# Larger prefetch slack for the X ring, with alternate blocks laid out in mirrored chunk order so that Y needs no slack

A Trainium2 kernel in raw Bass, reviewed for correctness before it was run.

## The reference

~~~python
import numpy as np
import jax
import jax.numpy as jnp
def _softmax(x, axis=-1):
    return jax.nn.softmax(x, axis=axis)
def _gelu(x):
    return jax.nn.gelu(x, approximate=True)
def _silu(x):
    return jax.nn.silu(x)
def _sigmoid(x):
    return jax.nn.sigmoid(x)
def _layernorm(x, axis=-1, eps=1e-05):
    m = jnp.mean(x, axis=axis, keepdims=True)
    v = jnp.var(x, axis=axis, keepdims=True)
    return (x - m) / jnp.sqrt(v + eps)
def _scatter_add(tgt, idx, src, axis=0):
    return tgt.at[idx].add(src)
def _segment_sum(src, seg, n):
    return jax.ops.segment_sum(src, seg, n)
kernel_name = 'mk_conv_seq_d2_conv_nchw16_r2_a29974'
def setup_inputs(seed: int=0):
    np.random.seed(seed)
    _w = jnp.asarray
    def _rec_inputs():
        import jax
        import jax.numpy as jnp
        _gk = jax.random.key(seed)
        x = -7.109e-05 + 0.9999 * jax.random.normal(jax.random.fold_in(_gk, 1), (1, 16, 1024, 1024), jnp.float32)
        return x
    x = _rec_inputs()
    def _L0_conv_setup():
        import jax, jax.numpy as jnp
        import numpy as np
        B, H, T, S = (1, 16, 1024, 1024)
        G, I = (1, 2)
        M = H // G
        key = jax.random.key(seed)
        ks = jax.random.split(key, 8)
        scale = 0.02
        return {'inputs': jax.random.normal(ks[0], (B, H, T, S), dtype=jnp.float32), 'w': jax.random.normal(ks[1], (G, M, M), dtype=jnp.float32) * scale, 'qw1': jax.random.normal(ks[2], (B, T, G, I, M), dtype=jnp.float32) * scale, 'qw2': jax.random.normal(ks[3], (B, T, G, I, M), dtype=jnp.float32) * scale, 'kw1': jax.random.normal(ks[4], (B, S, G, I, M), dtype=jnp.float32) * scale, 'kw2': jax.random.normal(ks[5], (B, S, G, I, M), dtype=jnp.float32) * scale, 'qdd': jax.random.normal(ks[6], (B, T, G, M), dtype=jnp.float32) * scale, 'kdd': jax.random.normal(ks[7], (B, S, G, M), dtype=jnp.float32) * scale}
    _L0_conv_all = _L0_conv_setup()
    _L0_conv_in = {k: v for k, v in _L0_conv_all.items() if k in ('w', 'qw1', 'qw2', 'kw1', 'kw2', 'qdd', 'kdd')}
    del _L0_conv_all
    def _L1_conv_setup():
        import jax, jax.numpy as jnp
        import numpy as np
        B, H, T, S = (1, 16, 1024, 1024)
        G, I = (1, 2)
        M = H // G
        key = jax.random.key(seed)
        ks = jax.random.split(key, 8)
        scale = 0.02
        return {'inputs': jax.random.normal(ks[0], (B, H, T, S), dtype=jnp.float32), 'w': jax.random.normal(ks[1], (G, M, M), dtype=jnp.float32) * scale, 'qw1': jax.random.normal(ks[2], (B, T, G, I, M), dtype=jnp.float32) * scale, 'qw2': jax.random.normal(ks[3], (B, T, G, I, M), dtype=jnp.float32) * scale, 'kw1': jax.random.normal(ks[4], (B, S, G, I, M), dtype=jnp.float32) * scale, 'kw2': jax.random.normal(ks[5], (B, S, G, I, M), dtype=jnp.float32) * scale, 'qdd': jax.random.normal(ks[6], (B, T, G, M), dtype=jnp.float32) * scale, 'kdd': jax.random.normal(ks[7], (B, S, G, M), dtype=jnp.float32) * scale}
    _L1_conv_all = _L1_conv_setup()
    _L1_conv_in = {k: v for k, v in _L1_conv_all.items() if k in ('w', 'qw1', 'qw2', 'kw1', 'kw2', 'qdd', 'kdd')}
    del _L1_conv_all
    return {'x': x, 'L0_conv_w': _L0_conv_in['w'], 'L0_conv_qw1': _L0_conv_in['qw1'], 'L0_conv_qw2': _L0_conv_in['qw2'], 'L0_conv_kw1': _L0_conv_in['kw1'], 'L0_conv_kw2': _L0_conv_in['kw2'], 'L0_conv_qdd': _L0_conv_in['qdd'], 'L0_conv_kdd': _L0_conv_in['kdd'], 'L1_conv_w': _L1_conv_in['w'], 'L1_conv_qw1': _L1_conv_in['qw1'], 'L1_conv_qw2': _L1_conv_in['qw2'], 'L1_conv_kw1': _L1_conv_in['kw1'], 'L1_conv_kw2': _L1_conv_in['kw2'], 'L1_conv_qdd': _L1_conv_in['qdd'], 'L1_conv_kdd': _L1_conv_in['kdd']}
def reference(x, L0_conv_w, L0_conv_qw1, L0_conv_qw2, L0_conv_kw1, L0_conv_kw2, L0_conv_qdd, L0_conv_kdd, L1_conv_w, L1_conv_qw1, L1_conv_qw2, L1_conv_kw1, L1_conv_kw2, L1_conv_qdd, L1_conv_kdd):
    import jax
    import jax.numpy as jnp
    def _L0_conv_ref(inputs, w, qw1, qw2, kw1, kw2, qdd, kdd):
        import jax, jax.numpy as jnp
        import numpy as np
        B, H, T, S = (1, 16, 1024, 1024)
        G, I = (1, 2)
        M = H // G
        b, h, t, s = inputs.shape
        x = inputs.reshape(b, G, h // G, t, s)
        wI = w + jnp.eye(w.shape[-1], dtype=w.dtype)
        ret = jnp.einsum('BGMTS,GMN->BGNTS', x, wI)
        hq = jnp.einsum('BGMTS,BTGIM->BGITS', x, qw1)
        ret = ret + jnp.einsum('BGITS,BTGIM->BGMTS', hq, qw2)
        hk = jnp.einsum('BGMTS,BSGIM->BGITS', x, kw1)
        ret = ret + jnp.einsum('BGITS,BSGIM->BGMTS', hk, kw2)
        ret = ret + x * qdd.transpose(0, 2, 3, 1)[:, :, :, :, None]
        ret = ret + x * kdd.transpose(0, 2, 3, 1)[:, :, :, None, :]
        return ret.reshape(b, h, t, s)
    def _L1_conv_ref(inputs, w, qw1, qw2, kw1, kw2, qdd, kdd):
        import jax, jax.numpy as jnp
        import numpy as np
        B, H, T, S = (1, 16, 1024, 1024)
        G, I = (1, 2)
        M = H // G
        b, h, t, s = inputs.shape
        x = inputs.reshape(b, G, h // G, t, s)
        wI = w + jnp.eye(w.shape[-1], dtype=w.dtype)
        ret = jnp.einsum('BGMTS,GMN->BGNTS', x, wI)
        hq = jnp.einsum('BGMTS,BTGIM->BGITS', x, qw1)
        ret = ret + jnp.einsum('BGITS,BTGIM->BGMTS', hq, qw2)
        hk = jnp.einsum('BGMTS,BSGIM->BGITS', x, kw1)
        ret = ret + jnp.einsum('BGITS,BSGIM->BGMTS', hk, kw2)
        ret = ret + x * qdd.transpose(0, 2, 3, 1)[:, :, :, :, None]
        ret = ret + x * kdd.transpose(0, 2, 3, 1)[:, :, :, None, :]
        return ret.reshape(b, h, t, s)
    def _gn(v, G=8, eps=1e-05):
        B_, C_, H_, W_ = v.shape
        g = v.reshape(B_, G, C_ // G, H_, W_)
        m = jnp.mean(g, axis=(2, 3, 4), keepdims=True)
        s = jnp.var(g, axis=(2, 3, 4), keepdims=True)
        return ((g - m) / jnp.sqrt(s + eps)).reshape(v.shape)
    def _ln_c(v, eps=1e-06):
        m = jnp.mean(v, axis=1, keepdims=True)
        s = jnp.var(v, axis=1, keepdims=True)
        return (v - m) / jnp.sqrt(s + eps)
    def _ln_t(v, eps=1e-05):
        m = jnp.mean(v, axis=-1, keepdims=True)
        s = jnp.var(v, axis=-1, keepdims=True)
        return (v - m) / jnp.sqrt(s + eps)
    def _to_tokens(v):
        B_, C_, H_, W_ = v.shape
        return v.reshape(B_, C_, H_ * W_).transpose(0, 2, 1)
    def _from_tokens(t, like):
        B_, C_, H_, W_ = like.shape
        return t.transpose(0, 2, 1).reshape(B_, C_, H_, W_)
    x = _L0_conv_ref(x, L0_conv_w, L0_conv_qw1, L0_conv_qw2, L0_conv_kw1, L0_conv_kw2, L0_conv_qdd, L0_conv_kdd)
    x = _L1_conv_ref(x, L1_conv_w, L1_conv_qw1, L1_conv_qw2, L1_conv_kw1, L1_conv_kw2, L1_conv_qdd, L1_conv_kdd)
    return x
_drawn_inputs = setup_inputs
def setup_inputs(seed=0):
    import zlib
    import numpy as np
    out = dict(_drawn_inputs(seed))
    spreads = {}
    factors = {'L0_conv_qw1': 8.0,
     'L0_conv_qw2': 8.0,
     'L0_conv_kw1': 8.0,
     'L0_conv_kw2': 8.0,
     'L0_conv_qdd': 2.851,
     'L0_conv_kdd': 2.847,
     'L1_conv_qw1': 8.0,
     'L1_conv_qw2': 8.0,
     'L1_conv_kw1': 8.0,
     'L1_conv_kw2': 8.0,
     'L1_conv_qdd': 2.851,
     'L1_conv_kdd': 2.847}
    for name, (base, spread) in spreads.items():
        noise = np.random.default_rng([zlib.crc32(name.encode()), seed]).standard_normal(out[name].shape)
        drawn = base * np.exp(spread * noise) if base else spread * noise
        out[name] = jnp.asarray(drawn.astype(out[name].dtype))
    for name, factor in factors.items():
        out[name] = (out[name] * factor).astype(out[name].dtype)
    return out
~~~

## The kernel before

This version passed the check below.

~~~python
import concourse.bass as bass
from concourse import mybir
from contextlib import ExitStack
P = 128
CH = 16
T, S = 1024, 1024
HALVES = 2
HALF = P // HALVES
PARTS = HALF // CH
EIGHTHS = HALVES * PARTS
COLS = S // EIGHTHS
WIDE = COLS // HALVES
ROWS = 128
BLOCKS = T // ROWS
RANK = 2
LAYERS = 2
PAIR = 2
PAIRS = ROWS // PAIR
CHUNK = 8
CHUNKS = ROWS // CHUNK
CHUNK2 = CHUNK // PAIR
SLACK = 3
NARROW = 4
GROUPS = WIDE // NARROW
INDEX = HALVES * NARROW
FEW = 4
QUADS = CHUNK // FEW
RING = 2
SLOTS = 4
OUT_SLOTS = 4
LAG = 2
SKEW = 2
QUARTERS = 4
QUARTER = COLS // QUARTERS
UNITS = QUARTERS * RANK
SIDE = COLS // 2
FIRST_ROWS = 32
PROD_FIRST = 2
PROD_OPS = 4
PROD_STORE = 11
RT0_FROM = 5
X_AT = (9, 11, 13)
WARM = 12
WHOLE_FIRST = 8
EXTRA = WHOLE_FIRST
PARAMS = 2 * RANK * CH + CH
DMA = 16
FLAT = CHUNK * COLS
BANK = 512
QUAD = FEW * COLS
COPIES = 3
ADDS = 2
def cross_conv_kernel(nc, x, first_rows, row_params, col_left, col_right0, col_right1, w, products, out):
    f32 = mybir.dt.float32
    ALU = mybir.AluOpType
    ACT = mybir.ActivationFunctionType
    ctx = ExitStack()
    with ctx:
        def sb(name, shape):
            return ctx.enter_context(nc.sbuf_tensor(name, shape, f32))
        def sem(name):
            return ctx.enter_context(nc.semaphore(name))
        ALL = PAIRS + SLACK * CHUNK2
        X = sb("X", [P, ALL, COLS, PAIR])
        Y = sb("Y", [P, ALL, COLS, PAIR])
        OUT = sb("OUT", [P, OUT_SLOTS, CHUNK2, COLS, PAIR])
        RT = sb("RT", [P, LAYERS, ROWS, CH])
        RS = sb("RS", [P, LAYERS, COLS, CH])
        WA = sb("WA", [P, SLOTS, BANK])
        WB = sb("WB", [P, SLOTS, BANK])
        PROD = sb("PROD", [P, LAYERS, RANK, CH, CH])
        QP = sb("QP", [P, LAYERS, PARAMS])
        ident = sb("ident", [P, P])
        mask = sb("mask", [P, PARTS])
        mask8 = sb("mask8", [P, EIGHTHS])
        delta = sb("delta", [P, CH])
        later = RT[:, 1].rearrange("q t n -> q (t n)")
        KL = later[:, 0:LAYERS * (RANK + 1) * COLS].rearrange("q (l i s) -> q l i s", l=LAYERS, i=RANK + 1)
        at = LAYERS * (RANK + 1) * COLS
        WI = later[:, at:at + LAYERS * CH].rearrange("q (l n) -> q l n", l=LAYERS)
        at += LAYERS * CH
        QF = later[:, at:at + PARAMS]
        at += PARAMS
        PF = later[:, at:at + RANK * CH * CH].rearrange("q (i c n) -> q i c n", i=RANK, c=CH)
        at += RANK * CH * CH
        sel = later[:, at:at + P]
        KR0 = OUT[0:EIGHTHS, :, :, :, :].rearrange("q a b c d -> q (a b c d)")[:, 0:RANK * COLS * CH]
        KR1 = [buf[:, PAIRS:ALL, :, :].rearrange("q a b c -> q (a b c)")[:, 0:RANK * SIDE * CH]
               .rearrange("q (i s n) -> q i s n", i=RANK, s=SIDE) for buf in (Y, X)]
        PAS = ctx.enter_context(nc.psum_tensor("PA", [P, RING * HALVES, BANK], f32))
        PA = [PAS[:, i] for i in range(RING * HALVES)]
        PBS = ctx.enter_context(nc.psum_tensor("PB", [P, RING * HALVES, BANK], f32))
        PB = [PBS[:, i] for i in range(RING * HALVES)]
        FILLED = PA + PB
        x_loaded = [sem(f"x_loaded{j}") for j in range(CHUNKS)]
        first_loaded = sem("first_loaded")
        left_loaded = sem("left_loaded")
        right_loaded = [sem(f"right_loaded{h}") for h in range(3)]
        q_loaded = sem("q_loaded")
        ident_step = sem("ident_step")
        ident_ready = sem("ident_ready")
        sel_ready = sem("sel_ready")
        mask_ready = sem("mask_ready")
        wi_ready = sem("wi_ready")
        base_ready = sem("base_ready")
        right_full = sem("right_full")
        unit_step = sem("unit_step")
        right_done = sem("right_done")
        rs1_done = sem("rs1_done")
        zeros_ready = sem("zeros_ready")
        warmed = sem("warmed")
        dve_step = sem("dve_step")
        prod_step = sem("prod_step")
        first_prod = sem("first_prod")
        first_stored = sem("first_stored")
        prod_ready = sem("prod_ready")
        prod_stored = sem("prod_stored")
        rt_first = sem("rt_first")
        rt_loaded = [sem(f"rt_loaded{l}") for l in range(LAYERS)]
        wa_ready = sem("wa_ready")
        wb_even = sem("wb_even")
        wb_odd = sem("wb_odd")
        a_full = sem("a_full")
        a_done = sem("a_done")
        b_full = sem("b_full")
        b_done = sem("b_done")
        stored = [sem(f"stored{n}") for n in range(OUT_SLOTS)]
        def first_groups(j):
            return j + min(j, WHOLE_FIRST)
        def t1_groups(k):
            return first_groups(0) if first(k) else (CHUNKS + GROUPS) * k + EXTRA
        def s2_groups(k):
            return (CHUNKS + GROUPS) * k + CHUNKS + EXTRA
        def s1_groups(k):
            return (GROUPS + CHUNKS) * k
        def t2_groups(k):
            return (GROUPS + CHUNKS) * k + GROUPS
        def t1_done(k):
            return COPIES * (CHUNKS + GROUPS) * k
        def s2_done(k):
            return COPIES * (CHUNKS + GROUPS) * k + COPIES * CHUNKS
        def s1_done(k):
            return ADDS * (GROUPS + CHUNKS) * k
        def t2_done(k):
            return ADDS * (GROUPS + CHUNKS) * k + ADDS * GROUPS
        def wb_made(groups):
            return groups // 2
        def even_made(groups):
            return groups // 2 + 1
        def pair_place(k):
            return SLACK * CHUNK2 * (k % 2)
        def pair_at(k, j):
            if j >= SLACK:
                return CHUNK2 * j
            return CHUNK2 * j + PAIRS * (k % 2)
        def t2_chunk(o):
            return (o + SLACK) % CHUNKS
        def first(k):
            return isinstance(k, int) and k == 0
        def block_of(buf, k):
            return buf[:, bass.ds(pair_place(k), PAIRS), :, :]
        def rows_of(buf, k, j):
            return buf[:, bass.ds(pair_at(k, j), CHUNK2), :, :]
        def by_quads(buf):
            return buf.rearrange("q (d j) s f -> q d (j s f)", j=HALVES)
        def mixed(quads, n):
            apart = QUAD // HALVES + (SIDE * PAIR if n == 0 else -SIDE * PAIR)
            return bass.AP(quads.tensor, quads.offset + n * SIDE * PAIR,
                           [list(quads.ap[0]), list(quads.ap[1]), [apart, HALVES], [1, SIDE * PAIR]])
        def row_of(buf, k, j, part, d, e, f):
            return rows_of(buf, k, j)[part, PAIR * d:PAIR * (d + 1), WIDE * e:WIDE * (e + 1), f]
        def column(buf, k, part, i, v):
            return mixed(by_quads(block_of(buf, k))[part], i)[:, :, :, PAIR * v:PAIR * (v + 1)]
        def column_in(bank, v):
            return bank.rearrange("q (d j e) -> q d j e", j=HALVES, e=INDEX)[:, :, :, PAIR * v:PAIR * (v + 1)]
        def row_in(bank, d, f):
            return bank.rearrange("q (d s f) -> q d s f", d=QUADS, f=PAIR)[:, d, :, f]
        def two(banks, slot):
            return banks[:, HALVES * (slot % RING):HALVES * (slot % RING + 1)]
        def spread_quarter(engine, dst, compact, ready):
            shape = [P, CHUNK, PARTS, CH]
            r = compact.unsqueeze(2).broadcast_to(shape)
            m = mask[:, :].unsqueeze(1).unsqueeze(3).broadcast_to(shape)
            engine.tensor_tensor(dst.rearrange("q (t a n) -> q t a n", t=CHUNK, a=PARTS), r, m, ALU.mult
                                 ).then_inc(ready, 1)
        def spread_whole(engine, dst, compact, ready):
            shape = [P, FEW, EIGHTHS, CH]
            r = compact.unsqueeze(2).broadcast_to(shape)
            m = mask8[:, :].unsqueeze(1).unsqueeze(3).broadcast_to(shape)
            engine.tensor_tensor(dst.rearrange("q (t p n) -> q t p n", t=FEW, p=EIGHTHS), r, m, ALU.mult
                                 ).then_inc(ready, 1)
        def s1_weights(engine, g, ready):
            spread_quarter(engine, WB[:, g % SLOTS], RS[:, 0, INDEX * g:INDEX * (g + 1)], ready)
        def t2_weights(engine, o, ready):
            row = CHUNK * t2_chunk(o)
            spread_quarter(engine, WB[:, o % SLOTS], RT[:, 1, row:row + CHUNK], ready)
        block = ctx.enter_context(nc.Block())
        @block.sync
        def _(sp):
            def load_x(k, j):
                sp.dma_start(rows_of(X, k, j).rearrange("q a s c -> q (a s c)"),
                             x[bass.ds(k * CHUNKS + j, 1)].rearrange("b q v -> (b q) v")).then_inc(x_loaded[j], DMA)
            def store(k, o):
                sp.dma_start(out[bass.ds(k * CHUNKS + t2_chunk(o), 1)].rearrange("b q v -> (b q) v"),
                             OUT[:, o % OUT_SLOTS].rearrange("q a s c -> q (a s c)")
                             ).then_inc(stored[o % OUT_SLOTS], DMA)
            def load_right(h, p):
                sp.dma_start(KR1[h][CH * p:CH * (p + 1)].rearrange("q i s n -> q (i s n)"),
                             col_right1[h, p:p + 1].broadcast_to([CH, RANK * SIDE * CH])
                             ).then_inc(right_loaded[1 + h], DMA)
            def load_q(step):
                sp.dma_start(QP[:, :, :].rearrange("q l v -> q (l v)"),
                             row_params[bass.ds(step, 1)].rearrange("b t v -> (b t) v")).then_inc(q_loaded, DMA)
            def store_products(place, src, signal):
                sp.dma_start(products[bass.ds(place, 1)].rearrange("b c t n -> (b t) c n"), src).then_inc(signal, DMA)
            def load_part(place, l, p, first_row, rows, signal):
                sp.dma_start(RT[CH * p:CH * (p + 1), l, first_row:first_row + rows].rearrange("q t n -> q (t n)"),
                             products[bass.ds(place, 1), :, first_row:first_row + rows]
                             .rearrange("b c t n -> (b c) (t n)")).then_inc(signal, DMA)
            def load_rows(place, l, first_row, rows, signal):
                for p in range(EIGHTHS):
                    load_part(place, l, p, first_row, rows, signal)
            def s_phase(k, more):
                sp.wait_ge(prod_stored, DMA * LAYERS * (k + 1))
                if first(k):
                    sp.wait_ge(right_done, UNITS)
                    sp.wait_ge(rs1_done, len(KR1))
                else:
                    sp.wait_ge(wb_even, CHUNKS * (k - 1) + CHUNKS)
                    sp.wait_ge(wb_odd, CHUNKS * (k - 1) + CHUNKS)
                sp.wait_ge(wa_ready, s2_groups(k))
                for g in range(GROUPS):
                    rt1, rt0 = g < EIGHTHS, more and RT0_FROM <= g < RT0_FROM + EIGHTHS
                    slack = more and g in X_AT
                    if g and (rt1 or rt0 or slack):
                        sp.wait_ge(b_done, s1_done(k) + ADDS * g)
                    elif not g and not first(k):
                        sp.wait_ge(b_done, t2_done(k - 1) + ADDS * CHUNKS)
                    if rt1:
                        load_part(LAYERS * k + 1, 1, g, 0, ROWS, rt_loaded[1])
                    if rt0:
                        load_part(LAYERS * k, 0, g - RT0_FROM, 0, ROWS, rt_loaded[0])
                    if slack:
                        load_x(k + 1, X_AT.index(g))
            def t_phase(k, more, params):
                for o in range(CHUNKS):
                    sp.wait_ge(b_done, t2_done(k) + ADDS * (o + 1))
                    store(k, o)
                    if more and o + SLACK < CHUNKS:
                        load_x(k + 1, o + SLACK)
                    if more and o == PROD_STORE:
                        sp.wait_ge(prod_ready, LAYERS * (k + 2))
                        for l in range(LAYERS):
                            store_products(LAYERS * (k + 1) + l, PROD[:, l, 0], prod_stored)
                        if params:
                            load_q(k + 2)
            sp.dma_start(QF, first_rows).then_inc(first_loaded, DMA)
            sp.dma_start(KR0, col_right0).then_inc(right_loaded[0], DMA)
            sp.dma_start(KL.rearrange("q l i s -> q (l i s)"), col_left).then_inc(left_loaded, DMA)
            sp.dma_start(WI.rearrange("q l n -> q (l n)"),
                         w.unsqueeze(0).broadcast_to([EIGHTHS, CH, LAYERS * CH])).then_inc(left_loaded, DMA)
            load_x(0, 0)
            sp.wait_ge(first_prod, 1)
            store_products(BLOCKS * LAYERS, PF[:, 0], first_stored)
            load_x(0, 1)
            sp.wait_ge(first_stored, DMA)
            load_rows(BLOCKS * LAYERS, 0, 0, FIRST_ROWS, rt_first)
            load_x(0, 2)
            load_rows(BLOCKS * LAYERS, 0, FIRST_ROWS, ROWS - FIRST_ROWS, rt_loaded[0])
            load_q(0)
            pieces = [(h, p) for h in range(len(KR1)) for p in range(EIGHTHS)]
            for j in range(SLACK, CHUNKS):
                load_x(0, j)
                for h, p in pieces[2 * (j - SLACK):2 * (j - SLACK) + 2]:
                    load_right(h, p)
            sp.wait_ge(prod_ready, LAYERS)
            for l in range(LAYERS):
                store_products(l, PROD[:, l, 0], prod_stored)
            load_q(1)
            s_phase(0, True)
            t_phase(0, True, True)
            with sp.Fori(1, BLOCKS - 2) as k:
                s_phase(k, True)
                t_phase(k, True, True)
            s_phase(BLOCKS - 2, True)
            t_phase(BLOCKS - 2, True, False)
            s_phase(BLOCKS - 1, False)
            t_phase(BLOCKS - 1, False, False)
            for slot in stored:
                sp.wait_ge(slot, DMA * BLOCKS * CHUNKS // OUT_SLOTS)
        @block.gpsimd
        def _(pool):
            def t1_matrices(k, j):
                pool.wait_ge(rt_loaded[0], DMA * EIGHTHS * (k + 1))
                pool.wait_ge(a_full, t1_groups(k) + j - SLOTS + 1)
                spread_quarter(nc.gpsimd, WA[:, j % SLOTS], RT[:, 0, CHUNK * j:CHUNK * (j + 1)], wa_ready)
            def s2_matrices(k, g):
                pool.wait_ge(a_full, s2_groups(k) + g - SLOTS + 1)
                spread_quarter(nc.gpsimd, WA[:, g % SLOTS], RS[:, 1, INDEX * g:INDEX * (g + 1)], wa_ready)
            def s1_matrices(k, g):
                if not (first(k) and g < SLOTS):
                    pool.wait_ge(b_full, s1_groups(k) + g - SLOTS + 1)
                s1_weights(nc.gpsimd, g, wb_odd)
            def t2_matrices(k, o):
                pool.wait_ge(rt_loaded[1], DMA * EIGHTHS * (k + 1))
                pool.wait_ge(b_full, t2_groups(k) + o - SLOTS + 1)
                t2_weights(nc.gpsimd, o, wb_odd)
            def s_phase(k, more):
                for step in range(GROUPS + LAG):
                    ahead = step + SLOTS
                    if step % 2 and step < GROUPS:
                        if ahead < GROUPS:
                            s1_matrices(k, ahead)
                        else:
                            t2_matrices(k, ahead - GROUPS)
                    ahead = step - LAG + SLOTS
                    if step >= LAG:
                        if ahead < GROUPS:
                            s2_matrices(k, ahead)
                        elif more:
                            t1_matrices(k + 1, ahead - GROUPS)
            def t_phase(k, more):
                for o in range(CHUNKS):
                    ahead = o + SLOTS
                    if o % 2 and ahead < CHUNKS:
                        t2_matrices(k, ahead)
                    elif o % 2 and more:
                        s1_matrices(k + 1, ahead - CHUNKS)
                    if more:
                        if ahead < CHUNKS:
                            t1_matrices(k + 1, ahead)
                        else:
                            s2_matrices(k + 1, ahead - CHUNKS)
            nc.gpsimd.memset(ident[:, :], 0.0).then_inc(ident_step, 1)
            nc.gpsimd.memset(sel, 0.0).then_inc(ident_step, 1)
            pool.wait_ge(ident_step, 2)
            nc.gpsimd.affine_select(out=ident[:, :], in_=ident[:, :], compare_op=ALU.not_equal, fill=1.0,
                                    base=0, pattern=[[-1, P]], channel_multiplier=1).then_inc(ident_ready, 1)
            nc.gpsimd.affine_select(out=sel, in_=sel, compare_op=ALU.not_equal, fill=1.0,
                                    base=0, pattern=[[-1, EIGHTHS], [0, CH]], channel_multiplier=1
                                    ).then_inc(sel_ready, 1)
            pool.wait_ge(mask_ready, 3)
            pool.wait_ge(rt_first, DMA * EIGHTHS)
            pool.wait_ge(warmed, 1)
            for j in range(CHUNKS):
                if CHUNK * j >= FIRST_ROWS:
                    pool.wait_ge(rt_loaded[0], DMA * EIGHTHS)
                for n in range(first_groups(j), first_groups(j + 1)):
                    if n >= SLOTS:
                        pool.wait_ge(a_full, n - SLOTS + 1)
                    if j < WHOLE_FIRST:
                        row = FEW * n
                        spread_whole(nc.gpsimd, WA[:, n % SLOTS], RT[:, 0, row:row + FEW], wa_ready)
                    else:
                        spread_quarter(nc.gpsimd, WA[:, n % SLOTS], RT[:, 0, CHUNK * j:CHUNK * (j + 1)], wa_ready)
            pool.wait_ge(right_done, UNITS)
            pool.wait_ge(rs1_done, len(KR1))
            for g in range(SLOTS):
                if g % 2:
                    s1_matrices(0, g)
                s2_matrices(0, g)
            s_phase(0, True)
            t_phase(0, True)
            with pool.Fori(1, BLOCKS - 1) as k:
                s_phase(k, True)
                t_phase(k, True)
            s_phase(BLOCKS - 1, False)
            t_phase(BLOCKS - 1, False)
        @block.scalar
        def _(act):
            def copy(dst, src):
                nc.scalar.activation(dst, src, ACT.Copy).then_inc(a_done, 1)
            def three_copies(dst, src):
                lower, upper = slice(0, HALF), slice(HALF, P)
                copy(dst[0], src[0])
                copy(dst[1][lower], src[1][upper])
                copy(dst[1][upper], src[1][lower])
            def first_t1_copies(j):
                act.wait_ge(a_full, first_groups(j + 1))
                three_copies([mixed(by_quads(rows_of(Y, 0, j)), i) for i in range(HALVES)],
                             [mixed(two(PAS, j), i) for i in range(HALVES)])
            def t1_copies(k, j):
                act.wait_ge(a_full, first_groups(j + 1) if first(k) else t1_groups(k) + j + 1)
                rows = by_quads(rows_of(Y, k, j)).rearrange("q d (j e s) -> q j e d s", j=HALVES, e=PAIR)
                sums = two(PAS, j).rearrange("q e (d j s) -> q j e d s", d=QUADS, j=HALVES)
                three_copies([rows[:, j] for j in range(HALVES)], [sums[:, j] for j in range(HALVES)])
            def s2_copies(k, g):
                act.wait_ge(a_full, s2_groups(k) + g + 1)
                at = NARROW * g
                columns = by_quads(block_of(X, k)).rearrange("q d (j i s) -> q j i d s", j=HALVES, i=HALVES)
                sums = two(PAS, g).rearrange("q i (d j s) -> q j i d s", j=HALVES, s=INDEX)
                three_copies([columns[:, j, :, :, INDEX * g:INDEX * (g + 1)] for j in range(HALVES)],
                             [sums[:, j] for j in range(HALVES)])
            def base(l):
                for n in range(CH):
                    nc.scalar.activation(RS[:, l, :, n:n + 1].rearrange("q s n -> q (s n)"), KL[:, l, RANK], ACT.Identity,
                                         bias=WI[:, l, n:n + 1], scale=delta[:, n:n + 1]).then_inc(base_ready, 1)
            def block_copies(k, more):
                for g in range(GROUPS):
                    s2_copies(k, g)
                if more:
                    for j in range(CHUNKS):
                        t1_copies(k + 1, j)
            act.wait_ge(wi_ready, LAYERS)
            for l in range(LAYERS):
                base(l)
            for j in range(WHOLE_FIRST):
                first_t1_copies(j)
            for j in range(WHOLE_FIRST, CHUNKS):
                t1_copies(0, j)
            block_copies(0, True)
            with act.Fori(1, BLOCKS - 1) as k:
                block_copies(k, True)
            block_copies(BLOCKS - 1, False)
        @block.vector
        def _(dve):
            step = [0]
            def chained(instruction):
                step[0] += 1
                instruction.then_inc(dve_step, 1)
                dve.wait_ge(dve_step, step[0])
            def masks():
                dve.wait_ge(ident_ready, 1)
                by = ident[:, :].rearrange("q (p c) -> q p c", c=CH)
                nc.vector.tensor_reduce(mask8[:, :], by, mybir.AxisListType.X, ALU.add).then_inc(mask_ready, 1)
                nc.vector.tensor_reduce(delta[:, :], by.rearrange("q p c -> q c p"), mybir.AxisListType.X, ALU.add
                                        ).then_inc(mask_ready, 1)
                dve.wait_ge(mask_ready, 2)
                nc.vector.tensor_tensor(mask[:, :], mask8[:, 0:PARTS], mask8[:, PARTS:EIGHTHS], ALU.add
                                        ).then_inc(mask_ready, 1)
                dve.wait_ge(mask_ready, 3)
            def first_matrices():
                dve.wait_ge(first_loaded, DMA)
                shape = [P, CH, CH]
                q1, q2 = ([QF[:, (RANK * j + i) * CH:(RANK * j + i + 1) * CH] for i in range(RANK)]
                          for j in range(2))
                for i in range(RANK):
                    chained(nc.vector.tensor_tensor(PF[:, i], q1[i].unsqueeze(2).broadcast_to(shape),
                                                    q2[i].unsqueeze(1).broadcast_to(shape), ALU.mult))
                chained(nc.vector.tensor_tensor(PF[:, 0], PF[:, 0], PF[:, 1], ALU.add))
                diagonal = PF[:, 0].rearrange("t c n -> t (c n)")[:, 0:CH * CH:CH + 1]
                nc.vector.tensor_tensor(diagonal, diagonal, QF[:, 2 * RANK * CH:PARAMS], ALU.add
                                        ).then_inc(first_prod, 1)
            def product_op(number, l, n):
                shape = [P, CH, CH]
                prod = PROD[:, l]
                before = (RANK + 1) * (LAYERS * number + l)
                if l == 0 and n == 0:
                    dve.wait_ge(q_loaded, DMA * (number + 1))
                    if not first(number):
                        dve.wait_ge(prod_stored, DMA * LAYERS * number)
                if n < RANK:
                    q1, q2 = (QP[:, l, (RANK * j + n) * CH:(RANK * j + n + 1) * CH] for j in range(2))
                    nc.vector.tensor_tensor(prod[:, n], q1.unsqueeze(2).broadcast_to(shape),
                                            q2.unsqueeze(1).broadcast_to(shape), ALU.mult).then_inc(prod_step, 1)
                elif n == RANK:
                    dve.wait_ge(prod_step, before + RANK)
                    nc.vector.tensor_tensor(prod[:, 0], prod[:, 0], prod[:, 1], ALU.add).then_inc(prod_step, 1)
                else:
                    dve.wait_ge(prod_step, before + RANK + 1)
                    diagonal = prod[:, 0].rearrange("t c n -> t (c n)")[:, 0:CH * CH:CH + 1]
                    nc.vector.tensor_tensor(diagonal, diagonal, QP[:, l, 2 * RANK * CH:PARAMS], ALU.add
                                            ).then_inc(prod_ready, 1)
            def unit_place(u):
                part, i = u // RANK, u % RANK
                return FILLED[u].rearrange("q (s n) -> q s n", n=CH), slice(QUARTER * part, QUARTER * (part + 1)), i
            def unit_product(u):
                bank, part, i = unit_place(u)
                dve.wait_ge(right_full, u + 1)
                nc.vector.tensor_tensor(bank, bank, KL[:, 0, i, part].unsqueeze(2).broadcast_to([P, QUARTER, CH]),
                                        ALU.mult).then_inc(unit_step, 1)
            def unit_sum(u):
                bank, part, i = unit_place(u)
                dve.wait_ge(unit_step, u + 1)
                dve.wait_ge(base_ready, CH)
                dve.wait_ge(right_done, u)
                at = RS[:, 0, part, :]
                nc.vector.tensor_tensor(at, bank, at, ALU.add).then_inc(right_done, 1)
            def columns_of_layer1(h):
                shape = [P, SIDE, CH]
                part = slice(SIDE * h, SIDE * (h + 1))
                dve.wait_ge(right_loaded[1 + h], DMA * EIGHTHS)
                for i in range(RANK):
                    chained(nc.vector.tensor_tensor(KR1[h][:, i], KL[:, 1, i, part].unsqueeze(2).broadcast_to(shape),
                                                    KR1[h][:, i], ALU.mult))
                chained(nc.vector.tensor_tensor(KR1[h][:, 0], KR1[h][:, 0], KR1[h][:, 1], ALU.add))
                dve.wait_ge(base_ready, LAYERS * CH)
                nc.vector.tensor_tensor(RS[:, 1, part, :], KR1[h][:, 0], RS[:, 1, part, :], ALU.add
                                        ).then_inc(rs1_done, 1)
            def add_columns(k, g):
                dve.wait_ge(b_full, s1_groups(k) + g + 1)
                for i in range(HALVES):
                    at = mixed(by_quads(block_of(Y, k)), i)[:, :, :, INDEX * g:INDEX * (g + 1)]
                    sums = two(PBS, g)[:, i].rearrange("q (d j s) -> q d j s", j=HALVES, s=INDEX)
                    nc.vector.tensor_tensor(at, sums, at, ALU.add).then_inc(b_done, 1)
            def add_rows(k, o):
                if not (first(k) and o < OUT_SLOTS):
                    dve.wait_ge(stored[o % OUT_SLOTS], DMA * (CHUNKS // OUT_SLOTS * k + o // OUT_SLOTS))
                results = by_quads(OUT[:, o % OUT_SLOTS]).rearrange("q d (j e s) -> q e d j s", j=HALVES, e=PAIR)
                for e in range(PAIR):
                    sums = two(PBS, o)[:, e].rearrange("q (d j s) -> q d j s", d=QUADS, j=HALVES)
                    nc.vector.tensor_tensor(results[:, e], sums, mixed(by_quads(rows_of(X, k, t2_chunk(o))), e), ALU.add
                                            ).then_inc(b_done, 1)
            def s_phase(k):
                dve.wait_ge(a_done, s2_done(k))
                for g in range(GROUPS):
                    add_columns(k, g)
                    ahead = g + SLOTS
                    if g % 2 == 0 and ahead < GROUPS:
                        s1_weights(nc.vector, ahead, wb_even)
                    elif g % 2 == 0:
                        dve.wait_ge(rt_loaded[1], DMA * EIGHTHS * (k + 1))
                        t2_weights(nc.vector, ahead - GROUPS, wb_even)
            def t_phase(k, more):
                dve.wait_ge(a_done, t1_done(k + 1))
                for o in range(CHUNKS):
                    dve.wait_ge(b_full, t2_groups(k) + o + 1)
                    ahead = o + SLOTS
                    if o % 2 == 0 and ahead < CHUNKS:
                        t2_weights(nc.vector, ahead, wb_even)
                    elif o % 2 == 0 and more:
                        s1_weights(nc.vector, ahead - CHUNKS, wb_even)
                    add_rows(k, o)
                    n = o - PROD_FIRST
                    if more and 0 <= n < LAYERS * PROD_OPS:
                        product_op(k + 1, n // PROD_OPS, n % PROD_OPS)
            nc.vector.memset(WA[:, 0, 0:2 * P], 0.0).then_inc(zeros_ready, 1)
            masks()
            first_matrices()
            dve.wait_ge(left_loaded, 2 * DMA)
            for l in range(LAYERS):
                nc.vector.tensor_tensor(WI[:, l, :], WI[:, l, :], delta[:, :], ALU.add).then_inc(wi_ready, 1)
            for u in range(RING * HALVES):
                unit_product(u)
            for u in range(UNITS):
                unit_sum(u)
                if RING * HALVES + u < UNITS:
                    unit_product(RING * HALVES + u)
            dve.wait_ge(right_done, UNITS)
            for g in range(0, SLOTS, 2):
                s1_weights(nc.vector, g, wb_even)
            columns_of_layer1(0)
            for n in range(LAYERS * PROD_OPS):
                product_op(0, n // PROD_OPS, n % PROD_OPS)
            columns_of_layer1(1)
            s_phase(0)
            t_phase(0, True)
            with dve.Fori(1, BLOCKS - 1) as k:
                s_phase(k)
                t_phase(k, True)
            s_phase(BLOCKS - 1)
            t_phase(BLOCKS - 1, False)
        @block.tensor
        def _(pe):
            def part(h):
                return slice(HALF * h, HALF * (h + 1))
            def matrix(weights, h, i):
                return weights[part(h), HALF * i:HALF * (i + 1)]
            def fill(u):
                nc.tensor.matmul(FILLED[u], sel[0:EIGHTHS], KR0[:, BANK * u:BANK * (u + 1)],
                                 start=True, stop=True).then_inc(right_full, 1)
            def warm_up():
                pe.wait_ge(zeros_ready, 1)
                for turn in range(WARM):
                    last = nc.tensor.matmul(PB[RING * HALVES - 1][:, 0:P], WA[:, 0, 0:P], WA[:, 0, P:2 * P],
                                            start=True, stop=True)
                last.then_inc(warmed, 1)
            def first_t1(j):
                pe.wait_ge(x_loaded[j], DMA)
                if j >= RING:
                    pe.wait_ge(a_done, COPIES * (j - RING + 1))
                else:
                    pe.wait_ge(right_done, HALVES * (j + 1))
                for d in range(QUADS):
                    n = first_groups(j) + d
                    pe.wait_ge(wa_ready, n + 1)
                    for r in range(FEW):
                        e, f = r // PAIR, r % PAIR
                        bank = two(PAS, j)[:, d].rearrange("q (j e s f) -> q e f j s", j=HALVES, e=PAIR, f=PAIR)
                        last = nc.tensor.matmul(bank[:, e, f], WA[:, n % SLOTS, P * r:P * (r + 1)],
                                                row_of(X, 0, j, slice(0, P), d, e, f), start=True, stop=True)
                    last.then_inc(a_full, 1)
            def rows_pass(weights, banks, buf, k, j):
                for turn in range(CHUNK // PAIR):
                    d, f = turn // PAIR, turn % PAIR
                    for h in range(HALVES):
                        for e in range(PAIR):
                            last = nc.tensor.matmul(row_in(banks[part(h ^ e), e], d, f),
                                                    matrix(weights, h, FEW * d + PAIR * e + f),
                                                    row_of(buf, k, j, part(h), d, e, f), start=True, stop=True)
                return last
            def columns_pass(weights, banks, buf, k, g):
                for turn in range(NARROW):
                    for h in range(HALVES):
                        for i in range(HALVES):
                            v = turn ^ (SKEW * i)
                            last = nc.tensor.matmul(column_in(banks[part(h ^ i), i], v), matrix(weights, h, NARROW * i + v),
                                                    column(buf, k, part(h), i, NARROW * g + v), start=True, stop=True)
                return last
            def t1(k, j):
                pe.wait_ge(x_loaded[j], DMA * (k + 1))
                n = t1_groups(k) + j if k else first_groups(j)
                pe.wait_ge(wa_ready, n + 1)
                pe.wait_ge(a_done, t1_done(k) + COPIES * (j - RING + 1))
                rows_pass(WA[:, n % SLOTS], two(PAS, j), X, k, j).then_inc(a_full, 1)
            def s1(k, g):
                if g % 2:
                    pe.wait_ge(wb_odd, wb_made(s1_groups(k) + g) + 1)
                else:
                    pe.wait_ge(wb_even, even_made(s1_groups(k) + g))
                if k or g >= RING:
                    pe.wait_ge(b_done, s1_done(k) + ADDS * (g - RING + 1))
                elif g == 0:
                    pe.wait_ge(right_done, UNITS)
                columns_pass(WB[:, g % SLOTS], two(PBS, g), X, k, g).then_inc(b_full, 1)
            def s2(k, g):
                pe.wait_ge(wa_ready, s2_groups(k) + g + 1)
                pe.wait_ge(a_done, s2_done(k) + COPIES * (g - RING + 1))
                pe.wait_ge(b_done, s1_done(k) + ADDS * (g + 1))
                columns_pass(WA[:, g % SLOTS], two(PAS, g), Y, k, g).then_inc(a_full, 1)
            def t2(k, o):
                if o % 2:
                    pe.wait_ge(wb_odd, wb_made(t2_groups(k) + o) + 1)
                else:
                    pe.wait_ge(wb_even, even_made(t2_groups(k) + o))
                pe.wait_ge(b_done, t2_done(k) + ADDS * max(0, o - RING + 1))
                rows_pass(WB[:, o % SLOTS], two(PBS, o), Y, k, t2_chunk(o)).then_inc(b_full, 1)
            warm_up()
            pe.wait_ge(sel_ready, 1)
            pe.wait_ge(right_loaded[0], DMA)
            for u in range(UNITS):
                fill(u)
            for j in range(WHOLE_FIRST):
                first_t1(j)
            for j in range(WHOLE_FIRST, CHUNKS):
                t1(0, j)
            for k in range(BLOCKS):
                for g in range(GROUPS + LAG):
                    if g < GROUPS:
                        s1(k, g)
                    if g >= LAG:
                        s2(k, g - LAG)
                    if g >= GROUPS:
                        t2(k, g - GROUPS)
                for o in range(CHUNKS):
                    if o >= LAG:
                        t2(k, o)
                    if k < BLOCKS - 1:
                        t1(k + 1, o)
def kernel(**inputs):
    import numpy as _np
    import concourse.bacc as _bacc
    from concourse import mybir as _mybir
    from concourse.bass_utils import run_bass_kernel_spmd as _run
    nc = _bacc.Bacc("TRN2", target_bir_lowering=False, num_devices=1, dynamic_dma_scratch_size=1024)
    par = {n: [_np.asarray(inputs[f"L{l}_conv_{n}"]) for l in range(LAYERS)]
           for n in ('w', 'qw1', 'qw2', 'qdd', 'kw1', 'kw2', 'kdd')}
    xs = _np.asarray(inputs['x']).reshape(CH, BLOCKS, CHUNKS, QUADS, PAIR, PAIR, HALVES, PARTS, HALVES, WIDE
                                          ).transpose(1, 2, 6, 7, 0, 3, 8, 4, 9, 5)
    xs = _np.stack([_np.stack([xs[:, :, :, :, :, :, e ^ j, e] for e in range(PAIR)], axis=6) for j in range(HALVES)],
                   axis=6)
    rows = [_np.concatenate([par['qw1'][l].reshape(T, RANK * CH), par['qw2'][l].reshape(T, RANK * CH),
                             par['qdd'][l].reshape(T, CH)], axis=1).reshape(BLOCKS, ROWS, PARAMS)
            for l in range(LAYERS)]
    following = _np.concatenate([rows[0][1:], _np.zeros_like(rows[0][:1])], axis=0)
    steps = _np.stack([following, rows[1]], axis=2)
    def columns(values, l):
        v = values.reshape((HALVES, PARTS, HALVES, GROUPS, NARROW) + values.shape[1:])
        v = v.transpose((0, 1, 3, 2, 4) + tuple(range(5, v.ndim)))
        return v if l == 0 else _np.stack([v[:, :, :, 0], v[::-1, :, :, 1]], axis=3)
    left, right = [], []
    for l in range(LAYERS):
        k1 = columns(par['kw1'][l].reshape(S, RANK, CH), l).reshape(HALVES, PARTS, COLS, RANK, CH)
        kd = columns(par['kdd'][l].reshape(S, 1, CH), l).reshape(HALVES, PARTS, COLS, 1, CH)
        left.append(_np.concatenate([k1, kd], axis=3).transpose(0, 1, 4, 3, 2))
        right.append(columns(par['kw2'][l].reshape(S, RANK, CH), l))
    left = _np.stack(left, axis=3)
    right0 = right[0].reshape(EIGHTHS, QUARTERS, QUARTER, RANK, CH).transpose(0, 1, 3, 2, 4)
    right1 = right[1].reshape(EIGHTHS, 2, SIDE, RANK, CH).transpose(1, 0, 3, 2, 4)
    weights = _np.stack([par['w'][l].reshape(CH, CH) for l in range(LAYERS)], axis=1)
    arrays = {"in_x_dram": xs.reshape(BLOCKS * CHUNKS, P, FLAT),
              "in_first_dram": rows[0][0],
              "in_rows_dram": steps.reshape(BLOCKS, ROWS, LAYERS * PARAMS),
              "in_left_dram": left.reshape(P, LAYERS * (RANK + 1) * COLS),
              "in_right0_dram": right0.reshape(EIGHTHS, RANK * COLS * CH),
              "in_right1_dram": right1.reshape(2, EIGHTHS, RANK * SIDE * CH),
              "in_w_dram": weights.reshape(CH, LAYERS * CH)}
    arrays = {name: _np.ascontiguousarray(a) for name, a in arrays.items()}
    aps = {name: nc.dram_tensor(name, a.shape, _mybir.dt.from_np(a.dtype), kind="ExternalInput").ap()
           for name, a in arrays.items()}
    products = nc.dram_tensor("products", (BLOCKS * LAYERS + 1, CH, ROWS, CH), _mybir.dt.float32).ap()
    out = nc.dram_tensor("out_0_dram", (BLOCKS * CHUNKS, P, FLAT), _mybir.dt.float32, kind="ExternalOutput").ap()
    cross_conv_kernel(nc, aps["in_x_dram"], aps["in_first_dram"], aps["in_rows_dram"], aps["in_left_dram"],
                      aps["in_right0_dram"], aps["in_right1_dram"], aps["in_w_dram"], products, out)
    r = _run(nc, [arrays], core_ids=[0])
    got = _np.asarray(r.results[0]["out_0_dram"]).reshape(BLOCKS, CHUNKS, HALVES, PARTS, CH, QUADS, HALVES, PAIR, WIDE,
                                                          PAIR)
    y = _np.empty((CH, BLOCKS, CHUNKS, QUADS, PAIR, PAIR, HALVES, PARTS, HALVES, WIDE), got.dtype)
    for p in range(HALVES):
        for j in range(HALVES):
            for e in range(PAIR):
                y[:, :, :, :, e, :, p ^ j, :, e ^ j] = got[:, :, p, :, :, :, j, e].transpose(3, 0, 1, 4, 6, 2, 5)
    return _np.ascontiguousarray(y.reshape(1, CH, T, S))
~~~

## The change

The change lets six chunks of the next block's input be loaded during the column phase, where three were loaded before. It pays for this by dropping the slack of Y: odd blocks are stored in mirrored chunk order and the second row pass runs from the last chunk to the first, so each Y place it frees is the one that the next block's first row pass fills. Both KR1 pieces now lie in the enlarged tail of X. The tensor engine now issues each first-pass chunk of the next block ahead of the second-pass chunk two further on.

~~~diff
--- before.py
+++ after.py
@@ -18,9 +18,9 @@
 PAIRS = ROWS // PAIR
 CHUNK = 8
 CHUNKS = ROWS // CHUNK
 CHUNK2 = CHUNK // PAIR
-SLACK = 3
+SLACK = 6
 NARROW = 4
 GROUPS = WIDE // NARROW
 INDEX = HALVES * NARROW
 FEW = 4
@@ -38,9 +38,9 @@
 PROD_FIRST = 2
 PROD_OPS = 4
 PROD_STORE = 11
 RT0_FROM = 5
-X_AT = (9, 11, 13)
+X_AT = (3, 5, 7, 9, 11, 13)
 WARM = 12
 WHOLE_FIRST = 8
 EXTRA = WHOLE_FIRST
 PARAMS = 2 * RANK * CH + CH
@@ -61,9 +61,9 @@
         def sem(name):
             return ctx.enter_context(nc.semaphore(name))
         ALL = PAIRS + SLACK * CHUNK2
         X = sb("X", [P, ALL, COLS, PAIR])
-        Y = sb("Y", [P, ALL, COLS, PAIR])
+        Y = sb("Y", [P, PAIRS, COLS, PAIR])
         OUT = sb("OUT", [P, OUT_SLOTS, CHUNK2, COLS, PAIR])
         RT = sb("RT", [P, LAYERS, ROWS, CH])
         RS = sb("RS", [P, LAYERS, COLS, CH])
         WA = sb("WA", [P, SLOTS, BANK])
@@ -84,10 +84,11 @@
         PF = later[:, at:at + RANK * CH * CH].rearrange("q (i c n) -> q i c n", i=RANK, c=CH)
         at += RANK * CH * CH
         sel = later[:, at:at + P]
         KR0 = OUT[0:EIGHTHS, :, :, :, :].rearrange("q a b c d -> q (a b c d)")[:, 0:RANK * COLS * CH]
-        KR1 = [buf[:, PAIRS:ALL, :, :].rearrange("q a b c -> q (a b c)")[:, 0:RANK * SIDE * CH]
-               .rearrange("q (i s n) -> q i s n", i=RANK, s=SIDE) for buf in (Y, X)]
+        behind = X[:, PAIRS:ALL, :, :].rearrange("q a b c -> q (a b c)")
+        KR1 = [behind[:, RANK * SIDE * CH * h:RANK * SIDE * CH * (h + 1)].rearrange("q (i s n) -> q i s n", i=RANK, s=SIDE)
+               for h in range(2)]
         PAS = ctx.enter_context(nc.psum_tensor("PA", [P, RING * HALVES, BANK], f32))
         PA = [PAS[:, i] for i in range(RING * HALVES)]
         PBS = ctx.enter_context(nc.psum_tensor("PB", [P, RING * HALVES, BANK], f32))
         PB = [PBS[:, i] for i in range(RING * HALVES)]
@@ -146,22 +147,21 @@
         def wb_made(groups):
             return groups // 2
         def even_made(groups):
             return groups // 2 + 1
-        def pair_place(k):
-            return SLACK * CHUNK2 * (k % 2)
-        def pair_at(k, j):
-            if j >= SLACK:
-                return CHUNK2 * j
-            return CHUNK2 * j + PAIRS * (k % 2)
+        def block_at(buf, k):
+            return SLACK * CHUNK2 * (k % 2) if buf is X else 0
+        def pair_at(buf, k, j):
+            mirrored = CHUNKS - 1 - 2 * j + (SLACK if buf is X else 0)
+            return CHUNK2 * j + CHUNK2 * mirrored * (k % 2)
         def t2_chunk(o):
-            return (o + SLACK) % CHUNKS
+            return CHUNKS - 1 - o
         def first(k):
             return isinstance(k, int) and k == 0
         def block_of(buf, k):
-            return buf[:, bass.ds(pair_place(k), PAIRS), :, :]
+            return buf[:, bass.ds(block_at(buf, k), PAIRS), :, :]
         def rows_of(buf, k, j):
-            return buf[:, bass.ds(pair_at(k, j), CHUNK2), :, :]
+            return buf[:, bass.ds(pair_at(buf, k, j), CHUNK2), :, :]
         def by_quads(buf):
             return buf.rearrange("q (d j) s f -> q d (j s f)", j=HALVES)
         def mixed(quads, n):
             apart = QUAD // HALVES + (SIDE * PAIR if n == 0 else -SIDE * PAIR)
@@ -641,13 +641,13 @@
                     if g >= LAG:
                         s2(k, g - LAG)
                     if g >= GROUPS:
                         t2(k, g - GROUPS)
-                for o in range(CHUNKS):
-                    if o >= LAG:
-                        t2(k, o)
+                for j in range(CHUNKS):
                     if k < BLOCKS - 1:
-                        t1(k + 1, o)
+                        t1(k + 1, j)
+                    if j + LAG < CHUNKS:
+                        t2(k, j + LAG)
 def kernel(**inputs):
     import numpy as _np
     import concourse.bacc as _bacc
     from concourse import mybir as _mybir
~~~

## The check

The check is the build for the chip, then a run in the instruction-level simulator with its race detector on. The run must end, and the outputs must be finite and agree with the reference within bounds. The ways it can end:

A. it passes
B. a data race: two accesses to the same memory (SBUF, PSUM or DRAM) that nothing orders, a PSUM bank conflict among them
C. a semaphore race: a wait that different increments can meet, or an increment or clear that is not ordered with a wait and can change what the wait sees
D. deadlock or hang: instructions wait on each other for ever, whether the build finds the cycle, the simulator stops, or the run times out
E. NaN or inf turns up in an output or on the way
F. wrong values: finite, but they differ from the reference by more than the check allows
G. a read of memory that was never written or still holds another tile's data, or an access out of bounds
H. the build refuses the kernel: no space, an operand or instruction that the hardware rules do not allow, or a check of the builder such as low-precision accumulation
I. the chip stops the program with an error

## The review, before the run

**Space.** X grows to 88 pairs (90112 bytes per partition) and Y shrinks to 64 (65536). The sum is 155648, as before. `behind` holds 24*256 = 6144 floats and the two KR1 pieces take 4096, so they fit and do not overlap.

**Place arithmetic.**
- X, even block: chunk j sits at place j. Odd block: place 21-j, so the block fills places 6..21. This agrees with `block_at` = 24 pairs.
- Y, odd block: place 15-j. Relative to the block start, X and Y therefore mirror alike, and the column passes line up.
- For even k, T2 step o frees X place 15-o, and `load_x(k + 1, o + SLACK)` targets 21-(o+6) = 15-o. For odd k both are 6+o. The load follows `b_done` for that step, so it is safe.
- For either parity, T2 step j frees the Y place that T1 chunk j of the next block writes. `t2(k, j)` precedes `t1(k + 1, j)` on the in-order tensor engine, and ACT copies only after `a_full` from the latter. Safe.
- Loads at `X_AT` go to places last read by block k-1, whose T2 is complete by then. For k = 0 they overwrite KR1 only after `rs1_done` reaches 2. Safe.
- `store` and `add_rows` both use `t2_chunk(o)`, so output indices agree.

**PE order in the T phase.** `t1(k+1, j)` needs loads released by T2 step j-6 at the latest, and that step was issued earlier. No cycle here. The PA and PB ring waits are unchanged.

**Dynamic offsets.** `pair_at` now yields negative multiples of `k % 2` for large j. The results stay in range (X pairs 0..84, Y pairs 0..60). Whether the builder's range analysis accepts the expression is a small doubt.

**Prologue loads: least trusted.** SP issues `load_x(0, 0)`, `load_x(0, 1)` and `load_x(0, 2)` by hand, then runs `for j in range(SLACK, CHUNKS)`. With SLACK = 3 that covered chunks 0..15. With SLACK = 6 the loop starts at 6, so chunks 3, 4 and 5 of block 0 are never loaded. The sixteen `pieces` still go out over j = 6..13, so KR1 is complete.

Following the engines from there:
- PE runs `first_t1(0)` to `first_t1(2)`, leaving `a_full` = 6. It then stops in `first_t1(3)` at `pe.wait_ge(x_loaded[j], DMA)`, because `x_loaded[3]` is 0.
- The next increment of `x_loaded[3]` is `load_x(1, 3)`, in `s_phase(0)` on SP at g = 9. Before it stands `sp.wait_ge(wa_ready, s2_groups(k))`, which is 24 for k = 0.
- GpSimd produces WA groups under `pool.wait_ge(a_full, n - SLOTS + 1)`. Group 9 needs 6 and passes; group 10 needs 7 and does not. `wa_ready` stays at 10.
- ACT waits in `first_t1_copies(3)` for `a_full` = 8, with `a_done` at 9.
- DVE finishes its set-up and products, then waits in `s_phase(0)` for `a_done` = 48.

SP waits for GpSimd, GpSimd for PE, and PE for a load that SP has not reached. Nothing breaks the cycle.

**What could fail sooner.** Up to that point block 0 uses X places 0..15 and KR1 uses 16..19, so the two are disjoint. Set-up semaphores are untouched. The wait on `x_loaded[3]` also keeps PE from reading the unwritten chunk, so neither NaN nor an unwritten read comes first. No race precedes the stall.

Chances: A 2%, B 2%, C 1%, D 89%, E 0%, F 1%, G 1%, H 4%, I 0%.
Forecast: D

## The result

The version deadlocked.

~~~text
DeadlockException: Deadlock detected!
simulate(): machine quiescent with 19 timeline(s) still parked — deadlock:
  core 0 I-113: parked on SemWait { wait: SyncWait { sync_type: semaphore, id: 143, ant_name: Some("wa_ready"), wait_mode: sem_ge_imm, wait_value: Some(24), wait_reg: None }, receive_overhead_ns: 0 }
  core 0 I-1429: parked on SemWait { wait: SyncWait { sync_type: semaphore, id: 146, ant_name: Some("a_full"), wait_mode: sem_ge_imm, wait_value: Some(8), wait_reg: None }, receive_overhead_ns: 8 }
  core 0 I-1430: parked on DeviceAcquire { device: Engine { engine: Activation, component: WAIT_STAGE }, role: OTHER, parts: DeviceParts { mask: 65535, mode: 0 } }
  core 0 I-1431: parked on DeviceAcquire { device: Engine { engine: Activation, component: WAIT_STAGE }, role: OTHER, parts: DeviceParts { mask: 65535, mode: 0 } }
  core 0 I-1433: parked on DeviceAcquire { device: Engine { engine: Activation, component: WAIT_STAGE }, role: OTHER, parts: DeviceParts { mask: 65535, mode: 0 } }
  core 0 I-1434: parked on DeviceAcquire { device: Engine { engine: Activation, component: WAIT_STAGE }, role: OTHER, parts: DeviceParts { mask: 65535, mode: 0 } }
  core 0 I-1435: parked on DeviceAcquire { device: Engine { engine: Activation, component: WAIT_STAGE }, role: OTHER, parts: DeviceParts { mask: 65535, mode: 0 } }
  core 0 I-1437: parked on DeviceAcquire { device: Engine { engine: Activation, component: WAIT_STAGE }, role: OTHER, parts: DeviceParts { mask: 65535, mode: 0 } }
  core 0 I-1438: parked on DeviceAcquire { device: Engine { engine: Activation, component: WAIT_STAGE }, role: OTHER, parts: DeviceParts { mask: 65535, mode: 0 } }
  core 0 I-1439: parked on DeviceAcquire { device: Engine { engine: Activation, component: WAIT_STAGE }, role: OTHER, parts: DeviceParts { mask: 65535, mode: 0 } }
  core 0 I-1445: parked on DeviceAcquire { device: Engine { engine: Activation, component: ISSUE_QUEUE }, role: OTHER, parts: DeviceParts { mask: 65535, mode: 0 } }
  core 0 I-2624: parked on SemWait { wait: SyncWait { sync_type: semaphore, id: 147, ant_name: Some("a_done"), wait_mode: sem_ge_imm, wait_value: Some(48), wait_reg: None }, receive_overhead_ns: 11 }
  core 0 I-3481: parked on SemWait { wait: SyncWait { sync_type: semaphore, id: 103, ant_name: Some("x_loaded3"), wait_mode: sem_ge_imm, wait_value: Some(16), wait_reg: None }, receive_overhead_ns: 12 }
  core 0 I-923: parked on SemWait { wait: SyncWait { sync_type: semaphore, id: 146, ant_name: Some("a_full"), wait_mo
~~~

## The repair

A later version passed the same check. Against the failing version:

~~~diff
--- before.py
+++ after.py
@@ -39,6 +39,7 @@
 PROD_OPS = 4
 PROD_STORE = 11
 RT0_FROM = 5
+FIRST_X = 3
 X_AT = (3, 5, 7, 9, 11, 13)
 WARM = 12
 WHOLE_FIRST = 8
@@ -269,9 +270,9 @@
             load_rows(BLOCKS * LAYERS, 0, FIRST_ROWS, ROWS - FIRST_ROWS, rt_loaded[0])
             load_q(0)
             pieces = [(h, p) for h in range(len(KR1)) for p in range(EIGHTHS)]
-            for j in range(SLACK, CHUNKS):
+            for j in range(FIRST_X, CHUNKS):
                 load_x(0, j)
-                for h, p in pieces[2 * (j - SLACK):2 * (j - SLACK) + 2]:
+                for h, p in pieces[2 * (j - FIRST_X):2 * (j - FIRST_X) + 2]:
                     load_right(h, p)
             sp.wait_ge(prod_ready, LAYERS)
             for l in range(LAYERS):
~~~

## Which parts matter

Each of these was run through the same check:

- only the part of the repair at lines 42 to 42 (from `X_AT = (3, 5, 7, 9, 11, 13)`) of the failing version: deadlocked, as before

## Why

`SLACK` had several jobs in the version before. Among them, it sized the tails of X and Y, and it was also the first chunk of SP's prologue loop, `for j in range(SLACK, CHUNKS):`. Ahead of that loop SP issues `load_x(0, 0)`, `load_x(0, 1)` and `load_x(0, 2)` by hand. With `SLACK = 3` the two parts covered chunks 0 to 15. With `SLACK = 6` the loop starts at 6, and block 0's chunks 3, 4 and 5 are never loaded. The loop itself was not edited; only the value it reads changed.

The stall follows engine by engine:

- **PE** completes `first_t1(0)` to `first_t1(2)`, two groups each, so `a_full` is 6. `first_t1(3)` opens with `pe.wait_ge(x_loaded[j], DMA)` and stops. The message shows `x_loaded3` awaited at 16.
- **GpSimd** waits `pool.wait_ge(a_full, n - SLOTS + 1)`. Group 9 needs 6 and is made. Group 10 needs 7, so `wa_ready` stays at 10. The message shows I-923 parked on `a_full`, and its value is cut off in the print.
- **ACT** has copied three chunks, so `a_done` is 9. `first_t1_copies(3)` needs `first_groups(4)` = 8, which matches I-1429.
- **DVE** waits in `s_phase(0)` for `s2_done(0)` = 48, which matches I-2624.
- **SP** has passed the prologue and waits in `s_phase(0)` at `sp.wait_ge(wa_ready, s2_groups(k))`, which is 24 and matches I-113.

The only remaining increments of `x_loaded[3]` come from later blocks. The first is `load_x(1, 3)`, issued at g = 9 of the loop below SP's wait for `wa_ready`. So SP waits for GpSimd, GpSimd waits for PE's seventh group, and PE waits for a load that lies after SP's wait. That load would not have supplied the data either: it fills place 18 of X with block 1, while `first_t1(3)` reads place 3.

The repair starts the loop at `FIRST_X`, which is 3. Chunks 3 to 5 of block 0 are then loaded, and each `x_loaded[j]` for them gets the 16 that PE waits for. The slice of `pieces` moves to the same origin so that all sixteen KR1 loads still go out once each, now over j = 3 to 10. Without that the slice would go negative at the new start and issue four of the loads twice.

This cures the fault, because the missing transfers are issued and no wait is weakened. The run of the part at line 42 added only the constant and deadlocked as before, so the cure lies in the loop hunk that uses it. The loop hunk alone was not run; without the constant it names something undefined.

The repair leaves `X_AT`, the mirrored places, the reversed `t2_chunk`, the shorter Y, the KR1 move and the new PE issue order as they were. The repaired version passes with all of them, so none of them is at fault.

## On a chip

Yes: on a chip the same semaphore would never reach 16, every engine would wait as here, and the execute would end in a timeout. This rests on the code's order of waits and loads, and on the Trainium skill's "Debugging Trainium Hangs" page, which lists unsatisfiable semaphore waits as a cause of kernel hangs; no chip run is shown.

## The review in hindsight

The review was right. The deciding step was to follow the changed constant into a line the diff does not show: "With SLACK = 6 the loop starts at 6, so chunks 3, 4 and 5 of block 0 are never loaded." It then looked for any other increment of `x_loaded[3]`, found `load_x(1, 3)`, and placed it after SP's own wait for 24 on `wa_ready`.

Its numbers agree with the tool: `x_loaded3` at 16, `a_full` at 8 for ACT, `a_done` at 48 for DVE and `wa_ready` at 24 for SP. Its value of 7 for GpSimd cannot be compared, because that line of the message is cut off.

It also separated a stall from an unwritten read, noting that PE's wait on `x_loaded[3]` keeps it off the missing chunk. The small doubt it kept about negative multiples in `pair_at` came to nothing, since the repaired version passes with them.

## What to carry to other kernels

When a constant changes value, read every use of it, including those outside the diff. A loop bound that happened to equal a size can stop meeting the hand-written steps in front of it. For each semaphore of an array, list the increments of the first trip by index, and check that each precedes, in its engine's order, any wait that depends on it. Defining a new name for the bound changes nothing until the loop uses it, as the partial run shows.
